# A change to a kernel

A Trainium2 kernel in raw Bass. Each change is traced through the code before it is run; then its result is given, and at the end why.

## The inputs

From the reference program:

~~~python
kernel_name = 'mk_macaron_d1_jaxref_r8_7b8f40'
_drawn_inputs = setup_inputs
def setup_inputs(seed: int=0):
    np.random.seed(seed)
    _w = jnp.asarray
    def _L0_attn_setup():
        import jax, jax.numpy as jnp
        import numpy as np
        B, N, D = (2, 256, 128)
        H, DH = (16, 64)
        SOFTCLAMP = 50.0
        SCALE = DH ** (-0.5)
        key = jax.random.key(seed)
        ks = jax.random.split(key, 5)
        std = D ** (-0.5)
        return {'x': jax.random.normal(ks[0], (B, N, D), dtype=jnp.float32), 'Wq': jax.random.normal(ks[1], (H * DH, D), dtype=jnp.float32) * std, 'Wk': jax.random.normal(ks[2], (H * DH, D), dtype=jnp.float32) * std, 'Wv': jax.random.normal(ks[3], (H * DH, D), dtype=jnp.float32) * std, 'Wo': jax.random.normal(ks[4], (D, H * DH), dtype=jnp.float32) * std}
    _L0_attn_in = _L0_attn_setup()
    def _L0_ffn_setup():
        import jax, jax.numpy as jnp
        import numpy as np
        EPS = 1e-08
        def _ternary_linear(x, w):
            alpha = jnp.mean(jnp.abs(w))
            w_t = jnp.sign(w) * (jnp.abs(w) > 0.5 * alpha).astype(w.dtype)
            w_q = w + jax.lax.stop_gradient(w_t - w)
            d = x.shape[-1]
            rms = jnp.sqrt(jnp.sum(x * x, axis=-1, keepdims=True)) / jnp.sqrt(jnp.asarray(d, x.dtype))
            x_norm = x / (rms + EPS)
            return jnp.einsum('bsd,fd->bsf', x_norm, w_q)
        key = jax.random.key(seed)
        k1, k2, k3 = jax.random.split(key, 3)
        d_model, d_ff = (128, 512)
        B, S = (4, 512)
        x = jax.random.normal(k1, (B, S, d_model), dtype=jnp.float32)
        w_up = jax.random.normal(k2, (d_ff, d_model), dtype=jnp.float32) * 0.02
        w_down = jax.random.normal(k3, (d_model, d_ff), dtype=jnp.float32) * 0.02
        return {'x': x, 'w_up': w_up, 'w_down': w_down}
    _L0_ffn_in = _L0_ffn_setup()
    _d = {'L0_attn_x': _L0_attn_in['x'], 'L0_attn_Wq': _L0_attn_in['Wq'], 'L0_attn_Wk': _L0_attn_in['Wk'], 'L0_attn_Wv': _L0_attn_in['Wv'], 'L0_attn_Wo': _L0_attn_in['Wo'], 'L0_ffn_w_up': _L0_ffn_in['w_up'], 'L0_ffn_w_down': _L0_ffn_in['w_down']}
    _x0 = _d['L0_attn_x']
    _d['L0_attn_x'] = jax.random.normal(jax.random.fold_in(jax.random.key(seed), 1), (1, 2048, 128), dtype=_x0.dtype)
    del _x0
    return _d
def setup_inputs(seed=0):
    import zlib
    import numpy as np
    out = dict(_drawn_inputs(seed))
    spreads = {}
    factors = {}
    for name, (base, spread) in spreads.items():
        noise = np.random.default_rng([zlib.crc32(name.encode()), seed]).standard_normal(out[name].shape)
        drawn = base * np.exp(spread * noise) if base else spread * noise
        out[name] = jnp.asarray(drawn.astype(out[name].dtype))
    for name, factor in factors.items():
        out[name] = (out[name] * factor).astype(out[name].dtype)
    return out
~~~

## The kernel

This version passes the check below. Parts that the changes do not touch are left out, as marked.

~~~python
from contextlib import ExitStack
import concourse.bass as bass
from concourse import mybir
ALU = mybir.AluOpType
ACT = mybir.ActivationFunctionType
F32 = mybir.dt.float32
F32R = mybir.dt.float32r
P = 128
CH = 512
TPC = CH // P
LEAD = 4
AHEAD = 2
PBUF = 5
ROT = 14
# ... lines 15 to 20 left out
def bass_macaron_block(nc: bass.Bass, x, wq, wk, wv, wo, w_up, w_down, out):
    _, N, D = x.shape
    F = w_up.shape[0]
    HDH = wq.shape[0]
    DH = 64
    PAIRS = HDH // P
    TILES = N // P
    CHUNKS = N // CH
    FT = F // P
    LN_EPS, RMS_EPS = 1e-5, 1e-8
# ... lines 31 to 33 left out
    UNITS_OF = causal_units(CHUNKS)
    UNITS = len(UNITS_OF)
# ... lines 36 to 44 left out
    JOBS = [
        (14, "WT", 0, 1), (16, "WoT", 0, 0), (17, "K", 3, 1), (18, "den", 3, 0), (19, "V", 3, 1), (21, "out", 3, 0),
        (22, "Q", 3, 1), (24, "K", 2, 1), (26, "V", 2, 1), (30, "den", 2, 0), (31, "K", 1, 1), (33, "out", 2, 0),
        (34, "V", 1, 1), (35, "Q", 2, 1), (37, "Q", 1, 1), (38, "den", 1, 0), (40, "K", 0, 1), (42, "den", 0, 0),
        (43, "out", 1, 0), (45, "V", 0, 1), (46, "out", 0, 0), (50, "Q", 0, 1),
    ]
    FIRST_JOBS = [(-1, "xa", 3, 0), (-1, "WT", 0, 0), (-1, "xa", 2, 0), (-1, "K", 3, 0), (-1, "Q", 3, 0),
# ... lines 52 to 58 stand in the diff
    NJ, NFJ = len(JOBS), len(FIRST_JOBS)
    NC = sum(CHAIN.get(j[1], 0) for j in JOBS)
    NFC = sum(CHAIN.get(j[1], 0) for j in FIRST_JOBS)
    assert NJ % 2 == 0 and len(JOBS) == len(LAST_JOBS) + 9 and JOBS == sorted(JOBS, key=lambda j: j[0])
    with ExitStack() as ctx:
        def sb(name, shape, dt=F32):
            return ctx.enter_context(nc.sbuf_tensor(name, shape, dt))
        def sem(name):
            return ctx.enter_context(nc.semaphore(name))
        psum = ctx.enter_context(nc.psum_tensor("psum", [P, 8, CH], F32))
        ident = sb("ident", [P, P])
        ones = sb("ones", [P, P])
        causal = sb("causal", [P, 2, P])
        X = sb("X", [P, TILES, D])
        w_up_nat = sb("w_up_nat", [P, FT, D])
        w_dn_nat = sb("w_dn_nat", [P, F])
        tern_neg = sb("tern_neg", [P, F])
        w_up_t = sb("w_up_t", [P, F], F32R)
        w_dn_t = sb("w_dn_t", [P, FT, D], F32R)
        abs_sum = sb("abs_sum", [P, 2])
        thr = sb("thr", [P, 4])
        stats = sb("stats", [P, TILES, 6])
        mv = sb("mv", [P, TILES, 2])
        root_in = sb("root_in", [P, 2, TILES])
        root_out = sb("root_out", [P, 2, TILES])
        small = sb("small", [P, TILES])
        scale_t = sb("scale_t", [P, TILES])
        shift_t = sb("shift_t", [P, TILES])
        xn = sb("xn", [P, 4, TPC, D])
        xaT = sb("xaT", [P, N])
        yT = sb("yT", [P, N])
# ... lines 90 to 92 left out
        V = sb("V", [P, TILES, P])
# ... lines 94 to 100 left out
        OT = sb("OT", [P, 2, CH])
# ... lines 102 to 108 left out
        WoT = sb("WoT", [P, D])
        xh = K1[:, 0, 0:2 * CH].rearrange("p (b n) -> p b n", b=2)
        xl = K1[:, 1, 0:2 * CH].rearrange("p (b n) -> p b n", b=2)
        hh, hl = ([T[:, part, :].rearrange("p (f n) -> p f n", f=FT) for T in (Qs, K2)] for part in range(2))
        h = probs[:, 0:4, :, :].rearrange("p a b n -> p (a b) n").rearrange("p (b f) n -> p b f n", b=2)
# ... lines 114 to 120 stand in the diff
        thr_summed = sem("thr_summed")
        tern_ready = sem("tern_ready")
        tern_turned = sem("tern_turned")
        tern_stored = sem("tern_stored")
        root_asked = sem("root_asked")
        root_done = sem("root_done")
        xn_ready = sem("xn_ready")
        xn_turned = sem("xn_turned")
        xh_ready = sem("xh_ready")
        xl_ready = sem("xl_ready")
        up_done = sem("up_done")
        gelu_done = sem("gelu_done")
        sq_done = sem("sq_done")
        h_split = sem("h_split")
        down_done = sem("down_done")
        ss_done = sem("ss_done")
        yT_stored = sem("yT_stored")
# ... lines 138 to 143 stand in the diff
        xaT_stored = sem("xaT_stored")
        raw_loaded = sem("raw_loaded")
        raw_o_loaded = sem("raw_o_loaded")
        side_done = sem("side_done")
# ... lines 148 to 150 left out
        scored = sem("scored")
        clamp_done = sem("clamp_done")
        exp_done = sem("exp_done")
        masked = sem("masked")
        summed = sem("summed")
        pv_done = sem("pv_done")
        normed = sem("normed")
# ... lines 158 to 162 left out
        def S(slot):
            return psum[:, 2 * slot:2 * slot + 2, :]
        def O(q):
# ... lines 166 to 176 stand in the diff
                    sp.dma_start(raw_qkv[:, i, :], w[pair]).then_inc(raw_loaded, 16)
            def swap_k(pair, c, taken):
                sp.wait_ge(side_taken, taken)
                sp.wait_ge(k_swapped, (pair * CHUNKS + rank[c]) * 32)
                cols = slice(CH * c, CH * (c + 1))
# ... lines 182 to 188 left out
            with sp.Fori(0, PAIRS - 1) as p:
                load_qkv(p + 1)
                for i, (_, kind, c, nxt) in enumerate(JOBS):
                    if kind == "K":
                        swap_k(p + 1, c, p * NJ + NFJ + i + 1)
                    if kind == "WoT":
                        sp.wait_ge(side_taken, p * NJ + NFJ + i + 1)
                        sp.dma_start(raw_o[:, :], wo_cols[p + 1]).then_inc(raw_o_loaded, 16)
            for r, c in enumerate(ORDER):
                sp.wait_ge(x_updated, CHUNKS + 1 + r)
                sp.dma_start(out_v[:, TPC * c:TPC * (c + 1), :], X[:, TPC * c:TPC * (c + 1), :]).then_inc(out_stored, 16)
            sp.wait_ge(out_stored, 16 * CHUNKS)
# ... lines 201 to 277 stand in the diff
                cols = slice(CH * c, CH * (c + 1))
                if not first:
                    pe.wait_ge(side_taken, base + i_in - 1)
                elif i_in > 1:
                    pe.wait_ge(side_taken, i_in - 1)
                if kind in "KQ":
                    w = slice("QK".index(kind), "QK".index(kind) + 1)
                    pe.matmul(bank, WTh[:, w, :], xah[:, cols], start=True, stop=False)
                    pe.matmul(bank, WTh[:, w, :], xal[:, cols], start=False, stop=False)
                    last = pe.matmul(bank, WTl[:, w, :], xah[:, cols], start=False, stop=True)
                elif kind == "V":
                    for t in range(TPC):
                        a = CH * c + P * t
                        last = pe.matmul(bank[:, P * t:P * (t + 1)], xaT[:, a:a + P], WvT[:, :],
                                         start=True, stop=True)
                elif kind == "WT":
                    pe.wait_ge(raw_loaded, (pair + 1) * 48)
                    for i in range(3):
                        last = pe.transpose(bank[:, P * i:P * (i + 1)], raw_qkv[:, i, :], ident[:, :])
                elif kind == "WoT":
                    pe.wait_ge(raw_o_loaded, (pair + 1) * 16)
                    last = pe.transpose(bank[:, 0:P], raw_o[:, :], ident[:, :])
                elif kind == "xa":
                    pe.wait_ge(xa_ready, rank[c] + 1)
                    for t in range(TPC):
                        last = pe.transpose(bank[:, P * t:P * (t + 1)], xn[:, rank[c], t, :], ident[:, :])
                elif kind == "fin":
                    out_i = next(i for i, e in enumerate(LAST_JOBS) if e[1:3] == ("out", c))
                    pe.wait_ge(side_taken, base + out_i + 1)
                    last = turn_tokens(bank, c)
                elif kind == "den":
                    pe.wait_ge(summed, pair * UNITS + last_unit[c] + 1)
                    for a in range(2):
                        last = pe.matmul(bank[DH * a:DH * (a + 1), :], ones[:, 0:DH], psums[:, rank[c] % 2, a, :],
                                         start=True, stop=True)
                elif kind == "out":
                    pe.wait_ge(normed, pair * CHUNKS + rank[c] + 1)
                    last = pe.matmul(bank, WoT[:, :], OT[:, rank[c] % 2, :], start=True, stop=True)
                last.then_inc(side_done, 1)
# ... lines 317 to 382 left out
            for s in range(0, ROT, 2):
                first_two_slots(s)
            with pe.Fori(0, PAIRS - 1) as p:
                for s in range(ROT, ROT + UNITS, 2):
# ... lines 387 to 438 stand in the diff
                                         scale=scale_t[:, i:i + 1])
                ins.then_inc(xa_ready, 1)
            def store_xa(r):
                i = next(i for i, e in enumerate(FIRST_JOBS) if e[1:3] == ("xa", ORDER[r]))
                cols = slice(CH * ORDER[r], CH * (ORDER[r] + 1))
# ... lines 444 to 454 stand in the diff
                c, jt, off = UNITS_OF[u]
                act.wait_ge(scored, pair * UNITS + u + 1)
                if not (fresh and u < 2):
                    act.wait_ge(exp_done, pair * UNITS + u - 1)
                act.activation(clamped[:, u % 2, :, off:CH], S(u % 2)[:, :, off:CH], ACT.Tanh,
                               scale=SCALE / SOFTCLAMP).then_inc(clamp_done, 1)
            def exps(pair, u, fresh=False):
                c, jt, off = UNITS_OF[u]
                act.wait_ge(clamp_done, pair * UNITS + u + 1)
                if not (fresh and u < PBUF):
                    act.wait_ge(pv_done, pair * UNITS + u + 1 - PBUF)
                    act.wait_ge(summed, pair * UNITS + u + 1 - PBUF)
                act.activation(probs[:, u % PBUF, :, off:CH], clamped[:, u % 2, :, off:CH], ACT.Exp,
                               scale=SOFTCLAMP).then_inc(exp_done, 1)
# ... lines 469 to 475 left out
            for s in range(ROT):
                slot(0, s, True)
                if s == 2:
                    store_xa(3)
            with act.Fori(0, PAIRS - 1) as p:
                for s in range(ROT, ROT + UNITS):
# ... lines 482 to 490 stand in the diff
            pool.memset(ident[:, :], 0.0).then_inc(consts_ready, 1)
            pool.wait_ge(consts_ready, 2)
            pool.affine_select(out=ident[:, :], in_=ident[:, :], pattern=[[-1, P]], compare_op=ALU.not_equal,
                               fill=1.0, base=0, channel_multiplier=1).then_inc(consts_ready, 1)
            pool.memset(causal[:, :, :], 1.0).then_inc(consts_ready, 1)
            pool.wait_ge(consts_ready, 4)
# ... lines 497 to 507 stand in the diff
                    pool.tensor_tensor(sq[:, 0, :], sq[:, 0, :], sq[:, 2, :], ALU.add).then_inc(gstep, 1)
            def mask(pair, u):
                c, jt, off = UNITS_OF[u]
                pool.wait_ge(exp_done, pair * UNITS + u + 1)
                tile = probs[:, u % PBUF, :, off:off + P]
                pool.tensor_tensor(tile, tile, causal[:, :, :], ALU.mult).then_inc(masked, 1)
            def add_probs(pair, u):
                c = UNITS_OF[u][0]
                pool.wait_ge(exp_done, pair * UNITS + u + 1)
                pool.wait_ge(summed, pair * UNITS + u)
# ... lines 518 to 523 stand in the diff
                if u in POOL_SUMS:
                    add_probs(pair, u)
            for s in range(ROT):
                slot(0, s)
            with pool.Fori(0, PAIRS - 1) as p:
                for s in range(ROT, ROT + UNITS):
# ... lines 530 to 534 left out
        def _(dve):
            steps = [0]
            def step(ins):
# ... lines 538 to 564 stand in the diff
                step(ins)
# ... lines 566 to 645 stand in the diff
                dve.tensor_copy(T[lo, 0, cols], bank[lo, :])
                dve.tensor_copy(T[hi, 1, cols], bank[hi, :]).then_inc(vchain, 1)
                dve.wait_ge(vchain, chain + 1)
                dve.tensor_tensor(T[hi, 0, cols], bank[lo, :], T[lo, 0, cols].bitcast(F32), ALU.subtract)
                return dve.tensor_tensor(T[lo, 1, cols], bank[hi, :], T[hi, 1, cols].bitcast(F32), ALU.subtract)
            def last_use(pair, units):
                return (pair - 1) * UNITS + units
            def take(i, base, entry, pair, chain, first=False):
                _, kind, c, _ = entry
                bank = side(i, first)
                cols = slice(CH * c, CH * (c + 1))
                dve.wait_ge(side_done, base + i + 1)
                if kind == "K":
                    if not first:
                        dve.wait_ge(scored, last_use(pair, first_unit[c] + TPC))
                    split(bank, c, K1, chain).then_inc(side_taken, 1)
                elif kind == "Q":
                    if not first:
                        dve.wait_ge(scored, last_use(pair, last_unit[c] + 1))
                    split(bank, c, Qs, chain).then_inc(side_taken, 1)
                elif kind == "V":
                    if not first:
                        dve.wait_ge(pv_done, last_use(pair, first_unit[c] + TPC))
# ... lines 669 to 702 left out
            def add_probs(pair, u):
# ... lines 704 to 708 left out
                else:
                    dve.wait_ge(exp_done, pair * UNITS + u + 1)
                dve.wait_ge(summed, pair * UNITS + u)
                total = psums[:, rank[c] % 2, :, off:CH]
                new = probs[:, u % PBUF, :, off:CH]
                if u == first_unit[c]:
                    dve.tensor_copy(total, new).then_inc(summed, 1)
                else:
                    dve.tensor_tensor(total, total, new, ALU.add).then_inc(summed, 1)
            def chain_before(jobs, i):
                return sum(CHAIN.get(e[1], 0) for e in jobs[:i])
            def slot(pair, s, jobs, base, chain):
                for i, e in enumerate(jobs):
                    if e[0] == s:
                        take(i, base, e, pair + 1 if e[3] else pair, chain + chain_before(jobs, i))
                u = s + AHEAD
                if u < UNITS:
                    add_probs(pair, u)
                elif jobs is not LAST_JOBS:
                    add_probs(pair + 1, u - UNITS)
            for s in range(-1, ROT):
                for i, e in enumerate(FIRST_JOBS):
                    if e[0] == s:
                        take(i, 0, e, 0, chain_before(FIRST_JOBS, i), first=True)
                if s == -1:
                    for u in range(AHEAD):
                        add_probs(0, u)
                else:
                    add_probs(0, s + AHEAD)
# ... lines 738 to 747 stand in the diff
    import concourse.bacc as _bacc
    from concourse import mybir as _mybir
# ... lines 750 to 761 left out
~~~

## The check

Each version is built for the chip and then run in the instruction-level simulator with its race detector on. The run must end, and the outputs must be finite and agree with the reference within bounds. A version can fail by a data race, a semaphore race, a deadlock, NaN or inf, wrong values, a read of memory that it has not written, or a refusal by the build. The simulator fills memory that was never written with NaN and refuses most reads of bytes that still belong to an earlier tile.

## Change 1, to the kernel above

~~~diff
--- before.py
+++ after.py
@@ -52,7 +52,7 @@
                   (-1, "K", 2, 0), (-1, "xa", 1, 0), (-1, "V", 3, 0), (-1, "K", 1, 0), (0, "xa", 0, 0),
                   (2, "V", 2, 0), (3, "K", 0, 0), (6, "V", 1, 0), (9, "Q", 2, 0), (10, "V", 0, 0), (12, "Q", 1, 0), (13, "Q", 0, 0)]
     LAST_JOBS = [(16, "WoT", 0, 0), (18, "den", 3, 0), (21, "out", 3, 0), (24, "fin", 3, 0), (30, "den", 2, 0),
-                 (33, "out", 2, 0), (36, "fin", 2, 0), (38, "den", 1, 0), (UNITS, "out", 1, 0), (UNITS, "den", 0, 0),
+                 (33, "out", 2, 0), (36, "fin", 2, 0), (38, "den", 1, 0), (UNITS, "den", 0, 0), (UNITS, "out", 1, 0),
                  (UNITS, "fin", 1, 0), (UNITS, "out", 0, 0), (UNITS, "fin", 0, 0)]
     ORDER = list(reversed(range(CHUNKS)))
     CHAIN = {"K": 1, "Q": 1, "WT": 1, "den": 3}
@@ -114,7 +114,8 @@
         hsq = [clamped[:, :, :, :].rearrange("p a b n -> p (a b) n"), psums[:, :, :, :].rearrange("p a b n -> p (a b) n")]
         consts_ready = sem("consts_ready")
         x_loaded = [sem(f"x_loaded{c}") for c in range(CHUNKS)]
-        ffn_w_loaded = sem("ffn_w_loaded")
+        w_up_loaded = sem("w_up_loaded")
+        w_dn_loaded = sem("w_dn_loaded")
         vstep = sem("vstep")
         gstep = sem("gstep")
         abs_summed = sem("abs_summed")
@@ -138,6 +139,8 @@
         y_turned = sem("y_turned")
         x_updated = sem("x_updated")
         yT_cleared = sem("yT_cleared")
+        thr_ready = sem("thr_ready")
+        tern_step = sem("tern_step")
         scale_ready = sem("scale_ready")
         xa_ready = sem("xa_ready")
         xah_stored = sem("xah_stored")
@@ -166,11 +169,18 @@
             return psum[:, 4 + q % 2, :]
         def side(i, first=False):
             return psum[:, 6 + (i if first else i + NFJ) % 2, :]
-        Y_BANK, SS_BANK = psum[:, 6, :], psum[:, 7, :]
+        def UP(r, f):
+            return psum[:, 1 + (FT * r + f) % 3, :]
+        TURN_BANK, Y_BANK, SS_BANK = psum[:, 0, :], psum[:, 4, :], psum[:, 5, :]
+        ALL_UNITS, ALL_NORMED = PAIRS * UNITS, PAIRS * CHUNKS
+        def tiles_of(r):
+            return slice(TPC * ORDER[r], TPC * (ORDER[r] + 1))
+        def last_job(kind, c):
+            return (PAIRS - 1) * NJ + NFJ + 1 + next(i for i, e in enumerate(LAST_JOBS) if e[1:3] == (kind, c))
         block = ctx.enter_context(nc.Block())
         @block.sync
         def _(sp):
-            for c in range(CHUNKS):
+            for c in ORDER:
                 sp.dma_start(X[:, TPC * c:TPC * (c + 1), :], x_v[:, TPC * c:TPC * (c + 1), :]).then_inc(x_loaded[c], 16)
             def load_qkv(pair):
                 for i, w in enumerate(wqkv_rows):
@@ -201,77 +211,96 @@
         @block.tensor
         def _(pe):
             pe.wait_ge(consts_ready, 3)
-            pe.wait_ge(abs_summed, 4)
+            pe.wait_ge(abs_summed, 2)
             pe.matmul(SS_BANK[:, 0:2], ones[:, :], abs_sum[:, :], start=True, stop=True).then_inc(thr_summed, 1)
-            pe.wait_ge(tern_ready, 2)
+            pe.wait_ge(tern_ready, 1)
             for f in range(FT):
-                pe.transpose(psum[:, 0, P * f:P * (f + 1)], w_up_nat[:, f, :], ident[:, :])
-            for f in range(FT):
-                last = pe.transpose(psum[:, 1, P * f:P * (f + 1)], w_dn_nat[:, P * f:P * (f + 1)], ident[:, :])
+                last = pe.transpose(psum[:, 6, P * f:P * (f + 1)], w_up_nat[:, f, :], ident[:, :])
             last.then_inc(tern_turned, 1)
-            pe.wait_ge(tern_stored, 2)
-            def turn_xn(n, free):
+            def turn_xn(k, r):
+                n = CHUNKS * k + r
                 pe.wait_ge(xn_ready, n + 1)
-                if free is not None:
-                    pe.wait_ge(*free)
+                if r > 0:
+                    pe.wait_ge(xl_ready, n)
+                elif k == 1:
+                    pe.wait_ge(clamp_done, ALL_UNITS)
                 for t in range(TPC):
-                    last = pe.transpose(psum[:, n % 2, P * t:P * (t + 1)], xn[:, n % 2, t, :], ident[:, :])
+                    last = pe.transpose(TURN_BANK[:, P * t:P * (t + 1)], xn[:, n % 2, t, :], ident[:, :])
                 last.then_inc(xn_turned, 1)
-            def ffn(k):
-                b = CHUNKS * k
-                def turn(c):
-                    n = b + c
-                    turn_xn(n, (xl_ready, b + c - 1) if c >= 2 else None)
-                turn(0)
-                for c in range(CHUNKS):
-                    if c + 1 < CHUNKS:
-                        turn(c + 1)
-                    pe.wait_ge(xl_ready, b + c + 1)
-                    pe.wait_ge(xh_ready, b + c + 1)
-                    for f in range(FT):
-                        if c > 0:
-                            pe.wait_ge(gelu_done, FT * (b + c - 1) + f + 1)
-                        bank = psum[:, 2 + f, :]
-                        w = w_up_t[:, P * f:P * (f + 1)]
-                        pe.matmul(bank, w, xh[:, c % 2, :], start=True, stop=False)
-                        pe.matmul(bank, w, xl[:, c % 2, :], start=False, stop=True).then_inc(up_done, 1)
-                    if c > 0:
-                        down(b, c - 1)
-                    if c > 1:
-                        sum_h(b, c - 2)
-                down(b, CHUNKS - 1)
-                sum_h(b, CHUNKS - 2)
-                sum_h(b, CHUNKS - 1)
-                for r in range(CHUNKS):
-                    turn_y(b, r)
-            def down(b, c):
-                if c > 0:
-                    pe.wait_ge(yT_stored, b + c)
+            def up(k, r):
+                n = CHUNKS * k + r
+                pe.wait_ge(xh_ready, n + 1)
+                pe.wait_ge(xl_ready, n + 1)
                 for f in range(FT):
-                    pe.wait_ge(h_split, FT * (b + c) + f + 1)
+                    if FT * r + f >= 3:
+                        pe.wait_ge(gelu_done, FT * n + f - 2)
+                    w = w_up_t[:, P * f:P * (f + 1)]
+                    pe.matmul(UP(r, f), w, xh[:, r % 2, :], start=True, stop=False)
+                    pe.matmul(UP(r, f), w, xl[:, r % 2, :], start=False, stop=True).then_inc(up_done, 1)
+            def down(k, r):
+                n = CHUNKS * k + r
+                if r > 0:
+                    pe.wait_ge(yT_stored, n)
+                elif k == 1:
+                    pe.wait_ge(normed, ALL_NORMED - 1)
+                for f in range(FT):
+                    pe.wait_ge(h_split, FT * n + f + 1)
                     w = w_dn_t[:, f, :]
-                    pe.matmul(Y_BANK, w, hh[c % 2][:, f, :], start=(f == 0), stop=False)
-                    last = pe.matmul(Y_BANK, w, hl[c % 2][:, f, :], start=False, stop=(f == FT - 1))
+                    pe.matmul(Y_BANK, w, hh[r % 2][:, f, :], start=(f == 0), stop=False)
+                    last = pe.matmul(Y_BANK, w, hl[r % 2][:, f, :], start=False, stop=(f == FT - 1))
+                    if r == CHUNKS - 1 and f == FT - 3:
+                        sum_last(n)
                 last.then_inc(down_done, 1)
-            def sum_h(b, c):
-                pe.wait_ge(gstep, 3 * (b + c + 1))
+            def sum_h(k, r):
+                n = CHUNKS * k + r
+                pe.wait_ge(gstep, 3 * ((CHUNKS - 1) * k + r + 1))
+                if k == 1 and r == 0:
+                    pe.wait_ge(normed, ALL_NORMED)
                 for t in range(TPC):
-                    i = TPC * c + t
-                    last = pe.matmul(SS_BANK[:, i:i + 1], hsq[c % 2][:, 0, P * t:P * (t + 1)], ones[:, 0:1],
+                    i = TPC * ORDER[r] + t
+                    last = pe.matmul(SS_BANK[:, i:i + 1], hsq[r % 2][:, 0, P * t:P * (t + 1)], ones[:, 0:1],
                                      start=True, stop=True)
                 last.then_inc(ss_done, 1)
-            def turn_y(b, r):
-                c = ORDER[r]
-                pe.wait_ge(yT_stored, b + c + 1)
+            def sum_last(n):
+                pe.wait_ge(sq_done, FT * (n + 1))
+                for t in range(TPC):
+                    i = TPC * ORDER[CHUNKS - 1] + t
+                    for f in range(FT):
+                        last = pe.matmul(SS_BANK[:, i:i + 1], hsq[1][:, f, P * t:P * (t + 1)], ones[:, 0:1],
+                                         start=(f == 0), stop=(f == FT - 1))
+                last.then_inc(ss_done, 1)
+            def turn_y(k, r):
+                pe.wait_ge(yT_stored, CHUNKS * k + r + 1)
                 if r >= 2:
-                    pe.wait_ge(x_updated, b + r - 1)
-                turn_tokens(psum[:, r % 2, :], c).then_inc(y_turned, 1)
+                    pe.wait_ge(x_updated, CHUNKS * k + r - 1)
+                turn_tokens(psum[:, r % 2, :], ORDER[r]).then_inc(y_turned, 1)
             def turn_tokens(bank, c):
                 for t in range(TPC):
                     last = pe.transpose(bank[:, P * t:P * (t + 1)],
                                         yT[:, CH * c + P * t:CH * c + P * (t + 1)], ident[:, :])
                 return last
-            ffn(0)
+            turn_xn(0, 0)
+            pe.wait_ge(tern_ready, 2)
+            for f in range(FT):
+                last = pe.transpose(psum[:, 7, P * f:P * (f + 1)], w_dn_nat[:, P * f:P * (f + 1)], ident[:, :])
+            last.then_inc(tern_turned, 1)
+            pe.wait_ge(tern_stored, 2)
+            turn_xn(0, 1)
+            up(0, 0)
+            turn_xn(0, 2)
+            up(0, 1)
+            down(0, 0)
+            turn_xn(0, 3)
+            up(0, 2)
+            down(0, 1)
+            sum_h(0, 0)
+            up(0, 3)
+            down(0, 2)
+            sum_h(0, 1)
+            sum_h(0, 2)
+            down(0, 3)
+            for r in range(CHUNKS):
+                turn_y(0, r)
             def job(i_in, base, entry, pair, first=False):
                 _, kind, c, _ = entry
                 bank = side(i_in, first)
@@ -387,52 +416,98 @@
                     two_slots(p, s, JOBS, p * NJ + NFJ)
             for s in range(ROT, UNITS, 2):
                 two_slots(PAIRS - 1, s, LAST_JOBS, (PAIRS - 1) * NJ + NFJ)
-            for i, e in enumerate(LAST_JOBS):
-                if e[0] >= UNITS:
-                    job(i, (PAIRS - 1) * NJ + NFJ, e, PAIRS - 1)
-            ffn(1)
+            def tail_job(kind, c):
+                i = next(i for i, e in enumerate(LAST_JOBS) if e[1:3] == (kind, c))
+                job(i, (PAIRS - 1) * NJ + NFJ, LAST_JOBS[i], PAIRS - 1)
+            tail_job("den", 0)
+            tail_job("out", 1)
+            turn_xn(1, 0)
+            tail_job("fin", 1)
+            up(1, 0)
+            turn_xn(1, 1)
+            tail_job("out", 0)
+            tail_job("fin", 0)
+            up(1, 1)
+            down(1, 0)
+            turn_xn(1, 2)
+            up(1, 2)
+            down(1, 1)
+            sum_h(1, 0)
+            turn_xn(1, 3)
+            up(1, 3)
+            down(1, 2)
+            sum_h(1, 1)
+            sum_h(1, 2)
+            down(1, 3)
+            for r in range(CHUNKS):
+                turn_y(1, r)
         @block.scalar
         def _(act):
-            def roots(n):
+            def roots(n, rows, tiles):
                 act.wait_ge(root_asked, n + 1)
-                act.activation(root_out[:, :, :], root_in[:, :, :], ACT.Sqrt).then_inc(root_done, 1)
-            def high_part(b, c):
-                act.wait_ge(xn_turned, b + c + 1)
-                if c >= 2:
-                    act.wait_ge(up_done, FT * (b + c - 1))
-                act.copy(xh[:, c % 2, :], psum[:, c % 2, :]).then_inc(xh_ready, 1)
-            def ffn(k):
-                b = CHUNKS * k
-                high_part(b, 0)
-                for c in range(CHUNKS):
-                    if c + 1 < CHUNKS:
-                        high_part(b, c + 1)
-                    for f in range(FT):
-                        act.wait_ge(up_done, FT * (b + c) + f + 1)
-                        if c >= 2:
-                            act.wait_ge(h_split, FT * (b + c - 2) + f + 1)
-                            act.wait_ge(sq_done, FT * (b + c - 2) + f + 1)
-                        act.activation(h[:, c % 2, f, :], psum[:, 2 + f, :], ACT.Gelu).then_inc(gelu_done, 1)
-                    if c > 0:
-                        store_y(b, c - 1)
-                    for f in range(FT):
-                        act.wait_ge(gelu_done, FT * (b + c) + f + 1)
-                        if c >= 2 and f == 0:
-                            act.wait_ge(ss_done, b + c - 1)
-                        o = hsq[c % 2][:, f, :]
-                        act.activation(o, h[:, c % 2, f, :], ACT.Square).then_inc(sq_done, 1)
-                store_y(b, CHUNKS - 1)
-            def store_y(b, c):
-                act.wait_ge(down_done, b + c + 1)
-                act.copy(yT[:, CH * c:CH * (c + 1)], Y_BANK).then_inc(yT_stored, 1)
-            act.dma_start(w_up_nat[:, :, :], w_up.rearrange("(t p) d -> p t d", p=P)).then_inc(ffn_w_loaded, 16)
-            act.dma_start(w_dn_nat[:, :], w_down).then_inc(ffn_w_loaded, 16)
-            roots(0)
-            ffn(0)
-            roots(1)
-            roots(2)
+                act.activation(root_out[:, 0:rows, tiles], root_in[:, 0:rows, tiles], ACT.Sqrt).then_inc(root_done, 1)
+            def high_part(k, r):
+                n = CHUNKS * k + r
+                act.wait_ge(xn_turned, n + 1)
+                if r >= 2:
+                    act.wait_ge(up_done, FT * (n - 1))
+                elif k == 1:
+                    act.wait_ge(scored, ALL_UNITS)
+                act.copy(xh[:, r % 2, :], TURN_BANK).then_inc(xh_ready, 1)
+            def gelus(k, r):
+                n = CHUNKS * k + r
+                for f in range(FT):
+                    act.wait_ge(up_done, FT * n + f + 1)
+                    if r >= 2:
+                        act.wait_ge(h_split, FT * (n - 2) + f + 1)
+                        act.wait_ge(sq_done, FT * (n - 2) + f + 1)
+                    elif k == 1 and f == 0:
+                        act.wait_ge(pv_done, ALL_UNITS)
+                        act.wait_ge(summed, ALL_UNITS)
+                    act.activation(h[:, r % 2, f, :], UP(r, f), ACT.Gelu).then_inc(gelu_done, 1)
+            def squares(k, r):
+                n = CHUNKS * k + r
+                for f in range(FT):
+                    act.wait_ge(gelu_done, FT * n + f + 1)
+                    if f == 0 and r >= 2:
+                        act.wait_ge(ss_done, n - 1)
+                    elif f == 0 and k == 1:
+                        act.wait_ge(*((exp_done, ALL_UNITS) if r == 0 else (side_done, last_job("den", 0))))
+                    act.activation(hsq[r % 2][:, f, :], h[:, r % 2, f, :], ACT.Square).then_inc(sq_done, 1)
+            def store_y(k, r):
+                act.wait_ge(down_done, CHUNKS * k + r + 1)
+                if k == 1:
+                    act.wait_ge(side_done, last_job("fin", ORDER[r]))
+                act.copy(yT[:, CH * ORDER[r]:CH * (ORDER[r] + 1)], Y_BANK).then_inc(yT_stored, 1)
+            act.dma_start(w_up_nat[:, :, :], w_up.rearrange("(t p) d -> p t d", p=P)).then_inc(w_up_loaded, 16)
+            act.dma_start(w_dn_nat[:, :], w_down).then_inc(w_dn_loaded, 16)
+            act.wait_ge(w_up_loaded, 16)
+            act.activation(hsq[0][:, 0, :], w_up_nat[:, :, :].rearrange("p t d -> p (t d)"), ACT.Abs,
+                           accum_out=abs_sum[:, 0:1]).then_inc(abs_summed, 1)
+            act.wait_ge(w_dn_loaded, 16)
+            act.activation(hsq[0][:, 1, :], w_dn_nat[:, :], ACT.Abs,
+                           accum_out=abs_sum[:, 1:2]).then_inc(abs_summed, 1)
+            act.wait_ge(thr_summed, 1)
+            act.mul(thr[:, 0:2], SS_BANK[:, 0:2], 0.5 / (F * D)).then_inc(thr_ready, 1)
+            act.mul(thr[:, 2:4], SS_BANK[:, 0:2], -0.5 / (F * D)).then_inc(thr_ready, 1)
+            act.wait_ge(tern_turned, 1)
+            act.copy(w_up_t[:, :], psum[:, 6, :]).then_inc(tern_stored, 1)
+            roots(0, 2, slice(0, TILES))
+            high_part(0, 0)
+            act.wait_ge(tern_turned, 2)
+            act.copy(w_dn_t[:, :, :].rearrange("p t d -> p (t d)"), psum[:, 7, :]).then_inc(tern_stored, 1)
+            high_part(0, 1)
+            for r in range(CHUNKS):
+                gelus(0, r)
+                if r > 0:
+                    store_y(0, r - 1)
+                squares(0, r)
+                if r + 2 < CHUNKS:
+                    high_part(0, r + 2)
+            store_y(0, CHUNKS - 1)
+            roots(1, 1, slice(0, TILES))
             def normalise_xa(r):
-                act.wait_ge(scale_ready, 1)
+                act.wait_ge(scale_ready, r + 1)
                 for t in range(TPC):
                     i = TPC * ORDER[r] + t
                     ins = act.activation(xn[:, r, t, :], X[:, i, :], ACT.Identity, bias=shift_t[:, i:i + 1],
@@ -444,11 +519,15 @@
                 act.wait_ge(side_done, i + 1)
                 act.copy(xah[:, cols], side(i, True)).then_inc(xah_stored, 1)
                 act.copy(xaT[:, cols], side(i, True)).then_inc(xaT_stored, 1)
+            roots(2, 1, tiles_of(0))
+            roots(3, 1, tiles_of(1))
             normalise_xa(0)
             normalise_xa(1)
             store_xa(0)
+            store_xa(1)
+            roots(4, 1, tiles_of(2))
+            roots(5, 1, tiles_of(3))
             normalise_xa(2)
-            store_xa(1)
             normalise_xa(3)
             store_xa(2)
             def clamp(pair, u, fresh=False):
@@ -482,9 +561,25 @@
                     slot(p, s)
             for s in range(ROT, UNITS):
                 slot(PAIRS - 1, s, last=True)
-            roots(3)
-            ffn(1)
-            roots(4)
+            roots(6, 2, slice(2 * TPC, TILES))
+            high_part(1, 0)
+            gelus(1, 0)
+            high_part(1, 1)
+            squares(1, 0)
+            gelus(1, 1)
+            roots(7, 2, slice(0, 2 * TPC))
+            store_y(1, 0)
+            squares(1, 1)
+            high_part(1, 2)
+            gelus(1, 2)
+            store_y(1, 1)
+            squares(1, 2)
+            high_part(1, 3)
+            gelus(1, 3)
+            store_y(1, 2)
+            squares(1, 3)
+            store_y(1, 3)
+            roots(8, 1, slice(0, TILES))
         @block.gpsimd
         def _(pool):
             pool.memset(ones[:, :], 1.0).then_inc(consts_ready, 1)
@@ -497,11 +592,21 @@
             pool.affine_select(out=causal[:, :, :], in_=causal[:, :, :], pattern=[[0, 2], [1, P]],
                                compare_op=ALU.is_ge, fill=0.0, base=0, channel_multiplier=-1).then_inc(consts_ready, 1)
             pool.wait_ge(consts_ready, 5)
+            def ternary(w, i):
+                pool.tensor_scalar(tern_neg[:, :], w, thr[:, 2 + i:3 + i], None, ALU.is_lt).then_inc(tern_step, 1)
+                pool.wait_ge(tern_step, 2 * i + 1)
+                pool.tensor_scalar(w, w, thr[:, i:i + 1], None, ALU.is_gt).then_inc(tern_step, 1)
+                pool.wait_ge(tern_step, 2 * i + 2)
+                pool.tensor_tensor(w, w, tern_neg[:, :], ALU.subtract).then_inc(tern_ready, 1)
+            pool.wait_ge(thr_ready, 2)
+            ternary(w_up_nat[:, :, :].rearrange("p t d -> p (t d)"), 0)
+            pool.wait_ge(tern_ready, 1)
+            ternary(w_dn_nat[:, :], 1)
             def sum_squares(k):
-                for c in range(CHUNKS):
-                    n = CHUNKS * k + c
-                    sq = hsq[c % 2]
-                    pool.wait_ge(sq_done, FT * (n + 1))
+                for r in range(CHUNKS - 1):
+                    n = (CHUNKS - 1) * k + r
+                    sq = hsq[r % 2]
+                    pool.wait_ge(sq_done, FT * (CHUNKS * k + r + 1))
                     pool.tensor_tensor(sq[:, 0, :], sq[:, 0, :], sq[:, 1, :], ALU.add).then_inc(gstep, 1)
                     pool.tensor_tensor(sq[:, 2, :], sq[:, 2, :], sq[:, 3, :], ALU.add).then_inc(gstep, 1)
                     pool.wait_ge(gstep, 3 * n + 2)
@@ -518,6 +623,8 @@
                 total = psums[:, rank[c] % 2, :, :]
                 pool.tensor_tensor(total, total, probs[:, u % PBUF, :, :], ALU.add).then_inc(summed, 1)
             sum_squares(0)
+            pool.wait_ge(y_turned, CHUNKS)
+            pool.memset(yT[:, :], 0.0).then_inc(yT_cleared, 1)
             def slot(pair, u):
                 if u in diag_rank:
                     mask(pair, u)
@@ -538,27 +645,6 @@
                 steps[0] += 1
                 ins.then_inc(vstep, 1)
                 dve.wait_ge(vstep, steps[0])
-            def ternary():
-                dve.wait_ge(ffn_w_loaded, 32)
-                w_up_flat = w_up_nat[:, :, :].rearrange("p t d -> p (t d)")
-                for i, w in enumerate((w_up_flat, w_dn_nat[:, :])):
-                    dve.scalar_tensor_tensor(tern_neg[:, :], w, -1.0, w, ALU.mult, ALU.max).then_inc(abs_summed, 1)
-                    dve.wait_ge(abs_summed, 2 * i + 1)
-                    dve.tensor_reduce(abs_sum[:, i:i + 1], tern_neg[:, :], mybir.AxisListType.X,
-                                      ALU.add).then_inc(abs_summed, 1)
-                    dve.wait_ge(abs_summed, 2 * i + 2)
-                dve.wait_ge(thr_summed, 1)
-                dve.tensor_scalar(thr[:, 0:2], SS_BANK[:, 0:2], 0.5 / (F * D), None, ALU.mult)
-                step(dve.tensor_scalar(thr[:, 2:4], SS_BANK[:, 0:2], -0.5 / (F * D), None, ALU.mult))
-                for i, w in enumerate((w_up_flat, w_dn_nat[:, :])):
-                    step(dve.tensor_scalar(tern_neg[:, :], w, thr[:, 2 + i:3 + i], None, ALU.is_lt))
-                    dve.scalar_tensor_tensor(w, w, thr[:, i:i + 1], tern_neg[:, :], ALU.is_gt,
-                                             ALU.subtract).then_inc(tern_ready, 1)
-                    dve.wait_ge(tern_ready, i + 1)
-                dve.wait_ge(tern_turned, 1)
-                dve.tensor_copy(w_up_t[:, :], psum[:, 0, :]).then_inc(tern_stored, 1)
-                dve.tensor_copy(w_dn_t[:, :, :].rearrange("p t d -> p (t d)"), psum[:, 1, :]).then_inc(tern_stored, 1)
-                dve.memset(yT[:, :], 0.0).then_inc(yT_cleared, 1)
             def statistics(c):
                 for t in range(TPC * c, TPC * (c + 1)):
                     ins = dve.bn_stats(stats[:, t, :], X[:, t, :])
@@ -566,80 +652,90 @@
                 for t in range(TPC * c, TPC * (c + 1)):
                     ins = dve.bn_aggr(mv[:, t, :], stats[:, t, :])
                 step(ins)
-            def norm_scale(n, with_rms):
-                step(dve.tensor_scalar(root_in[:, 0, :], mv[:, :, 1], LN_EPS, None, ALU.add))
+            def ask_roots(tiles, with_rms):
+                step(dve.tensor_scalar(root_in[:, 0, tiles], mv[:, tiles, 1], LN_EPS, None, ALU.add))
                 if with_rms:
-                    step(dve.reciprocal(small[:, :], root_in[:, 0, :]))
-                    ins = dve.tensor_tensor(root_in[:, 1, :], small[:, :], mv[:, :, 1], ALU.mult)
-                else:
-                    ins = dve.tensor_copy(root_in[:, 1, :], root_in[:, 0, :])
-                ins.then_inc(root_asked, 1)
-                if n == 0:
-                    ternary()
+                    step(dve.reciprocal(small[:, tiles], root_in[:, 0, tiles]))
+                    step(dve.tensor_tensor(root_in[:, 1, tiles], small[:, tiles], mv[:, tiles, 1], ALU.mult))
+                dve.sem_inc(root_asked, 1)
+            def norm_scale(n, tiles, with_rms):
                 dve.wait_ge(root_done, n + 1)
                 if with_rms:
-                    step(dve.scalar_tensor_tensor(small[:, :], root_out[:, 1, :], RMS_EPS, root_out[:, 0, :],
-                                                  ALU.add, ALU.mult))
-                    step(dve.reciprocal(scale_t[:, :], small[:, :]))
+                    step(dve.scalar_tensor_tensor(small[:, tiles], root_out[:, 1, tiles], RMS_EPS,
+                                                  root_out[:, 0, tiles], ALU.add, ALU.mult))
+                    step(dve.reciprocal(scale_t[:, tiles], small[:, tiles]))
                 else:
-                    step(dve.reciprocal(scale_t[:, :], root_out[:, 0, :]))
-            def normalise(n, c):
+                    step(dve.reciprocal(scale_t[:, tiles], root_out[:, 0, tiles]))
+            def normalise(k, r):
+                n = CHUNKS * k + r
                 if n >= 2:
                     dve.wait_ge(xn_turned, n - 1)
                 for t in range(TPC):
-                    i = TPC * c + t
+                    i = TPC * ORDER[r] + t
                     ins = dve.tensor_scalar(xn[:, n % 2, t, :], X[:, i, :], mv[:, i, 0:1], scale_t[:, i:i + 1],
                                             ALU.subtract, ALU.mult)
                 ins.then_inc(xn_ready, 1)
-            def low_part(b, c):
-                dve.wait_ge(xh_ready, b + c + 1)
-                if c >= 2:
-                    dve.wait_ge(up_done, FT * (b + c - 1))
-                dve.tensor_tensor(xl[:, c % 2, :], psum[:, c % 2, :], xh[:, c % 2, :].bitcast(F32),
+            def low_part(k, r):
+                n = CHUNKS * k + r
+                dve.wait_ge(xh_ready, n + 1)
+                if r >= 2:
+                    dve.wait_ge(up_done, FT * (n - 1))
+                dve.tensor_tensor(xl[:, r % 2, :], TURN_BANK, xh[:, r % 2, :].bitcast(F32),
                                   ALU.subtract).then_inc(xl_ready, 1)
-            def ffn(k, n_root):
-                b = CHUNKS * k
-                normalise(b, 0)
-                normalise(b + 1, 1)
-                low_part(b, 0)
-                for c in range(CHUNKS):
-                    if c + 1 < CHUNKS:
-                        low_part(b, c + 1)
-                    if c + 2 < CHUNKS:
-                        normalise(b + c + 2, c + 2)
-                    if c > 0:
-                        dve.wait_ge(down_done, b + c)
-                    for f in range(FT):
-                        dve.wait_ge(gelu_done, FT * (b + c) + f + 1)
-                        step(dve.tensor_copy(hh[c % 2][:, f, :], h[:, c % 2, f, :]))
-                        dve.tensor_tensor(hl[c % 2][:, f, :], h[:, c % 2, f, :], hh[c % 2][:, f, :].bitcast(F32),
-                                          ALU.subtract).then_inc(h_split, 1)
-                dve.wait_ge(ss_done, b + CHUNKS)
+            def split_h(k, r):
+                n = CHUNKS * k + r
+                if r > 0:
+                    dve.wait_ge(down_done, n)
+                for f in range(FT):
+                    dve.wait_ge(gelu_done, FT * n + f + 1)
+                    step(dve.tensor_copy(hh[r % 2][:, f, :], h[:, r % 2, f, :]))
+                    dve.tensor_tensor(hl[r % 2][:, f, :], h[:, r % 2, f, :], hh[r % 2][:, f, :].bitcast(F32),
+                                      ALU.subtract).then_inc(h_split, 1)
+            def down_scale(k, n_root):
+                dve.wait_ge(ss_done, CHUNKS * (k + 1))
                 dve.tensor_scalar(root_in[:, 0, :], SS_BANK[:, 0:TILES], 1.0 / F, None,
                                   ALU.mult).then_inc(root_asked, 1)
                 dve.wait_ge(root_done, n_root + 1)
                 step(dve.tensor_scalar(small[:, :], root_out[:, 0, :], RMS_EPS, 2.0, ALU.add, ALU.mult))
                 step(dve.reciprocal(scale_t[:, :], small[:, :]))
-                for r, c in enumerate(ORDER):
-                    dve.wait_ge(y_turned, b + r + 1)
-                    for t in range(TPC):
-                        i = TPC * c + t
-                        ins = dve.scalar_tensor_tensor(X[:, i, :], psum[:, r % 2, P * t:P * (t + 1)],
-                                                       scale_t[:, i:i + 1], X[:, i, :], ALU.mult, ALU.add)
-                    ins.then_inc(x_updated, 1)
-                    if k == 0:
-                        dve.wait_ge(x_updated, r + 1)
-                        statistics(c)
-            for c in range(CHUNKS):
+            def update(k, r):
+                dve.wait_ge(y_turned, CHUNKS * k + r + 1)
+                for t in range(TPC):
+                    i = TPC * ORDER[r] + t
+                    ins = dve.scalar_tensor_tensor(X[:, i, :], psum[:, r % 2, P * t:P * (t + 1)],
+                                                   scale_t[:, i:i + 1], X[:, i, :], ALU.mult, ALU.add)
+                ins.then_inc(x_updated, 1)
+            for c in ORDER:
                 dve.wait_ge(x_loaded[c], 16)
                 statistics(c)
-            norm_scale(0, True)
-            ffn(0, 1)
-            norm_scale(2, False)
-            dve.wait_ge(vstep, steps[0])
-            dve.scalar_tensor_tensor(shift_t[:, :], mv[:, :, 0], -1.0, scale_t[:, :], ALU.mult,
-                                     ALU.mult).then_inc(scale_ready, 1)
-            dve.memset(yT[:, :], 0.0).then_inc(yT_cleared, 1)
+            every = slice(0, TILES)
+            ask_roots(every, True)
+            norm_scale(0, every, True)
+            normalise(0, 0)
+            normalise(0, 1)
+            low_part(0, 0)
+            low_part(0, 1)
+            normalise(0, 2)
+            split_h(0, 0)
+            low_part(0, 2)
+            normalise(0, 3)
+            split_h(0, 1)
+            low_part(0, 3)
+            split_h(0, 2)
+            split_h(0, 3)
+            down_scale(0, 1)
+            def attention_scale(r):
+                norm_scale(2 + r, tiles_of(r), False)
+                dve.scalar_tensor_tensor(shift_t[:, tiles_of(r)], mv[:, tiles_of(r), 0], -1.0,
+                                         scale_t[:, tiles_of(r)], ALU.mult, ALU.mult).then_inc(scale_ready, 1)
+            for r in range(CHUNKS):
+                update(0, r)
+                if r > 0:
+                    attention_scale(r - 1)
+                dve.wait_ge(x_updated, r + 1)
+                statistics(ORDER[r])
+                ask_roots(tiles_of(r), False)
+            attention_scale(CHUNKS - 1)
             def split(bank, c, T, chain):
                 cols = slice(CH * c, CH * (c + 1))
                 lo, hi = slice(0, DH), slice(DH, P)
@@ -738,10 +834,37 @@
             with dve.Fori(0, PAIRS - 1) as p:
                 for s in range(ROT, ROT + UNITS):
                     slot(p, s, JOBS, p * NJ + NFJ, p * NC + NFC)
-            for s in range(ROT, UNITS + ROT):
+            for s in range(ROT, UNITS):
                 slot(PAIRS - 1, s, LAST_JOBS, (PAIRS - 1) * NJ + NFJ, (PAIRS - 1) * NC + NFC)
-            norm_scale(3, True)
-            ffn(1, 4)
+            def tail_take(kind, c):
+                i = next(i for i, e in enumerate(LAST_JOBS) if e[1:3] == (kind, c))
+                take(i, (PAIRS - 1) * NJ + NFJ, LAST_JOBS[i], PAIRS - 1,
+                     (PAIRS - 1) * NC + NFC + chain_before(LAST_JOBS, i))
+            late, early = slice(2 * TPC, TILES), slice(0, 2 * TPC)
+            ask_roots(late, True)
+            norm_scale(6, late, True)
+            normalise(1, 0)
+            tail_take("den", 0)
+            tail_take("out", 1)
+            normalise(1, 1)
+            low_part(1, 0)
+            tail_take("fin", 1)
+            low_part(1, 1)
+            tail_take("out", 0)
+            tail_take("fin", 0)
+            ask_roots(early, True)
+            split_h(1, 0)
+            norm_scale(7, early, True)
+            normalise(1, 2)
+            low_part(1, 2)
+            split_h(1, 1)
+            normalise(1, 3)
+            split_h(1, 2)
+            low_part(1, 3)
+            split_h(1, 3)
+            down_scale(1, 8)
+            for r in range(CHUNKS):
+                update(1, r)
 _INS = ["L0_attn_x", "L0_attn_Wq", "L0_attn_Wk", "L0_attn_Wv", "L0_attn_Wo", "L0_ffn_w_up", "L0_ffn_w_down"]
 def kernel(**inputs):
     import numpy as _np
~~~

### Trace

1. Hunks in order.
 - LAST_JOBS: "den" 0 now precedes "out" 1.
 - Semaphores: `w_up_loaded`/`w_dn_loaded` replace `ffn_w_loaded`. `thr_ready` and `tern_step` are new.
 - Banks: TURN 0, UP 1 to 3, Y 4, SS 5. The weight turns use banks 6 and 7. X loads run in ORDER.
 - PE: the weight transposes are split, and both FFNs are unrolled with `sum_last`. The tail jobs are interleaved.
 - ACT: absolute sums, thresholds and weight copies move here. `roots` takes rows and tiles. `scale_ready` becomes r + 1, and roots 2 to 5 are interleaved with `normalise_xa`/`store_xa`. The tail is unrolled.
 - Pool: the ternary work moves here, with one `yT` memset. `sum_squares` covers three chunks.
 - DVE: `ternary` and both `yT` memsets are removed. `ask_roots` is separate, and attention scale is done per chunk. The tail is unrolled.

2. Start-up weights. ACT waits `w_up_loaded` 16 and takes Abs into `hsq[0][:, 0, :]` with `abs_sum[:, 0:1]`, then does the same for w_down. PE waits `abs_summed` 2, which is all the increments. ACT waits `thr_summed` 1, reads bank 5 and writes `thr` in two parts. Pool waits `thr_ready` 2. Could Pool overwrite w_up_nat while Abs reads it? The chain abs_summed, thr_summed, thr_ready orders it. Pool's operands are all SBUF, so none falls under its PSUM ban.

3. Pool steps. For i=0 the waits are `tern_step` 1 and 2, then `tern_ready` 1. For i=1 they are 3 and 4. `tern_neg` is rewritten only after `pool.wait_ge(tern_ready, 1)`, so the cross-core caution for Pool is met by semaphores.

4. First FFN, PE against ACT. PE runs turn 0, weight turn, turn 1 (xl_ready 1), up 0. UP indices 0, 1, 2 use banks 1, 2, 3. Index 3 returns to bank 1 and waits `gelu_done` 1. ACT has copied w_up_t, done roots(0), high_part 0, w_dn_t and high_part 1, then the gelus. high_part 1 needs turn 1, which needs low_part 0, which needs xh_ready 1. This progresses.
 Next, turn 2 waits xl_ready 2. up 1 at f=3 waits gelu_done 5, and ACT reaches it after squares 0 and high_part 2 (up_done 4, xn_turned 3). down 0 waits h_split 4. store_y(0,0) follows.

5. Does the end of that FFN close? squares(0,2) waits ss_done 1, given by sum_h(0,0) after down 1, which waits yT_stored 1. squares(0,3) waits ss_done 2, given by sum_h(0,1) after down 2, which waits yT_stored 2. `sum_last` runs in down 3 at f = 1 and waits sq_done 16. Before squares 3, ACT needs store_y(0,2), on down_done 3. DVE waits ss_done 4, which PE gives. In bank 5, each column of `sum_last` finishes its four matmuls before the next column's start, so cleared bits hurt no open sum.

6. Banks at turn_y: bank 0 was last read by low_part 3 and bank 1 held index 15. down 3 waited h_split 16, which follows the last gelu, and up 3 waited xl_ready 4. Both banks are free.

7. Root counts. `ask_roots(every)` makes root_asked 1 and down_scale(0,1) makes 2. The attention asks make 3, 4, 5, 6. `dve.sem_inc` follows a completed `step`, whose wait on vstep covers the write, so the increment does not run ahead of the data. ACT roots(2) to roots(5) wait 3 to 6.

8. Does the interleaving on ACT close? ACT order: roots(2), roots(3), normalise_xa(0), normalise_xa(1), store_xa(0), store_xa(1), roots(4), roots(5). DVE order: update 0, ask; update 1, attention_scale(0), ask; update 2, attention_scale(1), ask; update 3, attention_scale(2), ask; attention_scale(3). The `take` calls come only afterwards.
 - roots(2) and roots(3) are satisfied by the first two asks (root_asked 3, 4). attention_scale(0) and (1) get root_done 3 and 4, and scale_ready reaches 2. normalise_xa(0) and (1) proceed and xa_ready is 2.
 - PE turn_y r=3 waits x_updated 2, so PE reaches FIRST_JOBS. Job 0 is ("xa", 3): xa_ready 1, i_in 0, no side_taken wait. side_done becomes 1 and store_xa(0) passes. Job 1 is "WT": i_in 1, no such wait, side_done 2.
 - Job 2 is ("xa", 2). The code says `elif i_in > 1: pe.wait_ge(side_taken, i_in - 1)`, so it needs side_taken 1.
 - store_xa(1) has i = 2 and does `act.wait_ge(side_done, i + 1)`, needing 3, which is job 2.

9. Who can raise side_taken to 1? store_xa increments only xah_stored and xaT_stored, and every ACT line up to this point is printed. PE and SP wait on it. Pool cannot read PSUM and is at its memset and slots. The printed increments are in DVE's `take`, which itself waits side_done. Some branches of `take` are left out, but they are all called after `attention_scale(CHUNKS - 1)`.

10. Where is DVE then? update 3 needs y_turned 4, available. attention_scale(2) calls norm_scale(4), which waits `root_done` 5. Root 5 is ACT's roots(4), placed behind store_xa(1). The ring is: ACT store_xa(1) waits PE job 2; PE job 2 waits side_taken 1 from DVE; DVE waits root_done 5 from ACT. In the old order all scale work preceded any xa job, so DVE was free to take job 0. The new order closes the cycle on every schedule.

11. Remaining places, briefly. `yT_cleared` now gets one increment where it had two. No waiter on it is printed, so nothing is concluded. In the tail, `tail_take("den", 0)` precedes "out" 1, matching the new LAST_JOBS order and its `chain_before` count. In the tail's first root requests, roots(6) and roots(7) match two asks and the 8th index matches down_scale(1, 8). None of the tail is reached.

12. Ranking: up to the stall, the traced accesses in steps 2 to 7 are ordered. The ring of steps 8 to 10 depends on no timing and is met before any attention unit runs. Forecast: the run stops with ACT, PE and DVE waiting on each other around store_xa(1), roots(4) and the second xa job.

Verdict before the run: it deadlocks (chance of passing: 3 in 100).

### Result

The version deadlocked.

~~~text
DeadlockException: Deadlock detected!
simulate(): machine quiescent with 32 timeline(s) still parked — deadlock:
  core 0 I-1787: parked on SemWait { wait: SyncWait { sync_type: semaphore, id: 138, ant_name: Some("side_done"), wait_mode: sem_ge_imm, wait_value: Some(3), wait_reg: None }, receive_overhead_ns: 8 }
  core 0 I-2630: parked on SemWait { wait: SyncWait { sync_type: semaphore, id: 144, ant_name: Some("exp_done"), wait_mode: sem_ge_imm, wait_value: Some(1), wait_reg: None }, receive_overhead_ns: 35 }
[cut]
~~~

## Trying a fix

Steps 8 to 10 found this ring. The `side_done` 3 at I-1787 is the wait of `store_xa(1)`; `exp_done` 1 at I-2630 is a later consumer, likely Pool's. The repair must put `roots(4)` and `roots(5)` before `store_xa(1)`, which returns behind `normalise_xa(2)`.

~~~diff
--- before.py
+++ after.py
@@ -525,8 +525,8 @@
             normalise_xa(1)
             store_xa(0)
-            store_xa(1)
             roots(4, 1, tiles_of(2))
             roots(5, 1, tiles_of(3))
             normalise_xa(2)
+            store_xa(1)
             normalise_xa(3)
             store_xa(2)
~~~

`roots(4)` and `roots(5)` now need only requests that DVE issues before any `take`, so DVE can reach job 0 and raise `side_taken` to 1 for PE job 2. `store_xa(0)` needs only job 0 and stays. The unrolled tail also closes on the printed waits. The main risk is `yT_cleared`: it gets one increment where it had two, and a left-out wait for 2 would deadlock next. Chance of passing: 66 in 100.

The patched version passed the check.

The pass confirms that the ring is gone in the simulator, with the tail and `yT_cleared` as the change left them; the patched version was not run on a chip. This is a cure, and per-chunk scales stay. It gives up storing chunk `ORDER[1]` before the last two roots. "Must" is too strong: by the printed waits, an early `take` of job 0 would also break this ring (not run; the "xa" branch of `take` is left out). "Likely Pool's" rests on left-out lines. Placing the store behind `normalise_xa(2)` was not tested alone.

## Why change 1 failed

The deciding rule comes from the code: each engine meets its waits in program order. Before the change one set of attention roots served all chunks, so ACT had no attention root left to give once the first jobs began. Moving `roots(4, ...)` alone would not suffice: `attention_scale(3)` still needs `roots(5, ...)` (not run). The Trainium skill's page on debugging hangs names unsatisfiable semaphore waits as a cause, so a chip would hang too (not run).

The trace in hindsight. Steps 8 to 10 decided it and hold. The message prints a wait for `side_done` 3 and names no engine; that it is the wait of `store_xa(1)`, the first edge of the ring, follows from the code, since DVE cannot have reached `take`. The other two edges rest on the code alone. Step 11 drew nothing from the change in `yT_cleared`, and step 9 noted that some branches of `take` are left out, without depending on them. The pass of the patched version shows that the tail order and the single `yT_cleared` increment, both untouched by the repair, do not fail in the simulator.

To carry over. When one global computation is split into per-chunk requests interleaved with jobs on several in-order engines, list each engine's waits in order and check that the engine freeing a job's bank can reach that release without a result queued behind the same job.
